# A change to a kernel

A Trainium2 kernel in Tile for eight cores. Each change is traced through the code before it is run; then its result is given, and at the end why.

## The inputs

From the reference program:

~~~python
kernel_name = 'mk_vit_tower_d1_tok_img2048_r4_ff6c5d'
~~~

The reference program's inputs, by name, type and shape, before any split over the cores:

~~~text
x: bfloat16 [16, 192, 64, 2]
L0_tok_log_dt: bfloat16 [192]
L0_tok_B_ri: bfloat16 [192, 64, 2]
L0_tok_inv_A_real: bfloat16 [192, 64]
L0_tok_A_imag: bfloat16 [192, 64]
L0_attn_Wq: bfloat16 [512, 512]
L0_attn_Wk: bfloat16 [512, 512]
L0_attn_Wv: bfloat16 [512, 1024]
L0_attn_Wg: bfloat16 [512, 1024]
L0_attn_Wo: bfloat16 [1024, 512]
L0_attn_g_norm_weight: bfloat16 [128]
L0_ffn_W_gate: bfloat16 [16, 512]
L0_ffn_W_qkv: bfloat16 [1536, 512]
~~~

## The kernel

This version passes the check below.

~~~python
import numpy as np
import ml_dtypes
import concourse.bass as bass
import concourse.tile as tile
from concourse import mybir
from concourse.libnrt import PhysicalAddress, get_dma_mask_from_physical, logical_to_physical_core_id
F32 = mybir.dt.float32
BF = mybir.dt.bfloat16
ALU = mybir.AluOpType
ACTF = mybir.ActivationFunctionType
AX = mybir.AxisListType
NCORES = 8
TL = 24
T = 192
HID = 512
GROUPS = [list(range(8))]
MAGIC = 12582912.0
TWO_PI = 6.283185
INV_2PI = float(1.0 / (2.0 * np.pi))
ORDER = [int(c) for c in "0000000001121212121200120211112121221222221"]
SQA = (0, 1)
LMIN, LMAX = 1.0e-20, 1.0e30
LJ = (1.0, 0.0, 128.0, 256.0, 384.0)
KSCALE = float(1.0 / np.sqrt(32.0))
def input_shard_spec():
    ax = ("core_a", "core_b", "hbm")
    return {
        "x": (None, ax, None, None),
        "L0_tok_log_dt": (ax,),
        "L0_ffn_W_qkv": (ax, None),
        "L0_tok_B_ri": (ax, None, None),
        "L0_tok_inv_A_real": (ax, None),
        "L0_tok_A_imag": (ax, None),
    }
def _bf(a):
    return np.ascontiguousarray(a.astype(ml_dtypes.bfloat16))
def _consts():
    p = np.arange(128)
    c = {}
    c["ident"] = np.eye(128, dtype=np.float32)
    c["nident"] = -np.eye(128, dtype=np.float32)
    swap = np.zeros((128, 128), np.float32)
    for m in range(128):
        swap[(m // 64) * 64 + ((m % 64) + 32) % 64, m] = 1.0
    c["swap"] = swap
    c["ones512"] = np.full((128, 128), 1.0 / 512, np.float32)
    c["m0"] = (p[None, :] >= p[:, None]).astype(np.float32)
    c["m2"] = c["m0"] * (p[None, :] // 64 == p[:, None] // 64)
    c["ones128"] = np.full((128, 128), 1.0 / 128, np.float32)
    sb = np.zeros((128, 16), np.float32)
    for h in range(32):
        sb[h, h % 16] = 128.0
    c["selb"] = sb
    c["iota"] = np.tile(np.arange(16, dtype=np.float32)[None], (128, 1))
    names = ["ident", "nident", "ones512", "swap", "m0", "m2", "ones128", "selb", "iota"]
    offs, o = {}, 0
    for n in names:
        offs[n] = (o, c[n].shape[1])
        o += c[n].shape[1]
    cst = _bf(np.concatenate([c[n] for n in names], 1))
    bm = np.zeros((96, 5 * TL + TL * 128), np.float32)
    for g in range(3):
        for t in range(TL):
            for j, l in enumerate(LJ):
                bm[g * 32 + t, j * TL + t] = l
            bm[g * 32 + t, 5 * TL + t * 128:5 * TL + (t + 1) * 128] = np.arange(128)
    bm[24] = 1.0
    bmat = _bf(bm)
    li = np.zeros((128, 5, 64), np.float32)
    li[24, 3] = 0.25
    lhs0 = _bf(li.reshape(128, 320))
    d = np.arange(64)
    inv_freq = 1.0 / 10000.0 ** (np.arange(0, 64, 2) / 64.0)
    t = np.arange(T)
    fr = t[None, :] * inv_freq[d % 32][:, None]
    cos, sin = np.cos(fr), np.sin(fr) * np.where(d < 32, -1.0, 1.0)[:, None]
    rt = np.zeros((128, 4, 4, T), np.float64)
    for h in range(8):
        l2 = np.log2(1.0 - 2.0 ** (-5.0 - h))
        gq = 2.0 ** (l2 * t) / 8.0
        gk = 2.0 ** (-l2 * t)
        r = slice((h % 2) * 64, (h % 2) * 64 + 64)
        rt[r, 0, h // 2] = cos * gq
        rt[r, 1, h // 2] = sin * gq
        rt[r, 2, h // 2] = cos * gk
        rt[r, 3, h // 2] = sin * gk
    rope = _bf(rt.reshape(128, 4 * 4 * T).astype(np.float32))
    return cst, offs, bmat, rope, lhs0
def kernel(tc, ins, outs):
    nc = tc.nc
    out = outs[0]
    V, S, G, PE = nc.vector, nc.scalar, nc.gpsimd, nc.tensor
    cst_np, offs, bmat_np, rope_np, lhs0_np = _consts()
    cst_d = nc.inline_tensor(cst_np, name="k_cst")
    bmat_d = nc.inline_tensor(bmat_np, name="k_bmat")
    rope_d = nc.inline_tensor(rope_np, name="k_rope")
    lhs0_d = nc.inline_tensor(lhs0_np, name="k_lhs0")
    ic_np = np.zeros((128, 2), np.float32)
    ic_np[64:, 0] = 1.0
    ic_np[:64, 1] = 1.0
    ic_d = nc.inline_tensor(ic_np, name="k_ic")
    from contextlib import ExitStack
    with ExitStack() as es:
        cp = es.enter_context(tc.tile_pool(name="cp", bufs=1))
        es2 = ExitStack()
        sp_ = es2.enter_context(tc.tile_pool(name="ssm", bufs=1))
        pools = {"ps": es2.enter_context(tc.tile_pool(name="ps", bufs=8, space=bass.MemoryType.PSUM))}
        def bank(dt=F32):
            return pools["ps"].tile([128, 512 if dt == F32 else 1024], dt, name="bk" if dt == F32 else "bkb", tag="bk")
        def pair():
            return bank()[:, 0:384].rearrange("p (j t) -> p j t", j=2)
        warm = sp_.tile([128, 512], BF, name="warm")
        V.memset(warm[:], 0.0)
        wps = bank()
        for i in range(11):
            PE.matmul(out=wps[:], lhsT=warm[:, 0:128], rhs=warm[:], start=True, stop=True)
        S.preload_act_table_set("natural_log_exp_and_others")
        ldt = sp_.tile([TL, 1], BF, name="ldt")
        nc.sync.dma_start(out=ldt[:], in_=ins["L0_tok_log_dt"][:].rearrange("(t o) -> t o", o=1))
        prm = sp_.tile([TL, 2, 64], BF, name="prm")
        nc.sync.dma_start(out=prm[:, 1, :], in_=ins["L0_tok_inv_A_real"][:, :])
        nc.sync.dma_start(out=prm[:, 0, :], in_=ins["L0_tok_A_imag"][:, :])
        NB = 5 * TL + TL * 128
        bmat = sp_.tile([128, NB], BF, name="bmat")
        V.memset(bmat[96:128, :], 0.0)
        nc.sync.dma_start(out=bmat[0:96, 0:1144], in_=bmat_d[:, 0:1144])
        lhs = sp_.tile([128, 320], BF, name="lhs")
        nc.sync.dma_start(out=lhs[:], in_=lhs0_d[:, :])
        nc.sync.dma_start(out=bmat[0:96, 1144:], in_=bmat_d[:, 1144:])
        cst = cp.tile([128, cst_np.shape[1]], BF, name="cst")
        nc.sync.dma_start(out=cst[:, 0:384], in_=cst_d[:, 0:384])
        bri = sp_.tile([TL, 64, 2], BF, name="bri")
        nc.gpsimd.dma_start(out=bri[:], in_=ins["L0_tok_B_ri"][:, :, :])
        ic = sp_.tile([128, 2], F32, name="ic")
        nc.gpsimd.dma_start(out=ic[:], in_=ic_d[:, :])
        cx = sp_.tile([128, 3, 128], BF, name="cx")
        xf = ins["x"][:, :, :, :].rearrange("c t n r -> (c t) (n r)")
        nc.sync.dma_start(out=cx[:], in_=xf.rearrange("(k p) f -> p k f", p=128))
        eps = cp.tile([128, 1], F32, name="eps")
        G.memset(eps[:], 1e-5)
        def cc(name, rows=128):
            o, n = offs[name]
            return cst[0:rows, o:o + n]
        rope = cp.tile([128, 4, 4, T], BF, name="rope")
        wq = cp.tile([128, 4, 512], BF, name="wq")
        wkk = cp.tile([128, 4, 512], BF, name="wkk")
        wv = cp.tile([128, 4, 1024], BF, name="wv")
        wg = cp.tile([128, 4, 1024], BF, name="wg")
        wo = cp.tile([128, 8, 512], BF, name="wo")
        gt = [cp.tile([128, 8, 512], BF, name=f"gath{i}") for i in range(3)]
        wfT = cp.tile([128, 24, 4, 64], BF, name="wfT")
        wfq = cp.tile([128, 4, 512], BF, name="wfq")
        wsend = cp.tile([128, 832], BF, name="wsend")
        wgT = wsend[:, 768:832].rearrange("p (a c) -> p a c", a=4)
        gnw = cp.tile([128, 1], BF, name="gnw")
        def ld(t, n):
            nc.sync.dma_start(out=t[:], in_=ins[n][:, :].rearrange("(k p) f -> p k f", p=128))
        ld(wq, "L0_attn_Wq")
        ld(wkk, "L0_attn_Wk")
        wf0 = sp_.tile([128, 512], BF, name="wf0")
        nc.sync.dma_start(out=wf0[:], in_=ins["L0_ffn_W_qkv"][0:128, :])
        wf1 = sp_.tile([64, 512], BF, name="wf1")
        nc.sync.dma_start(out=wf1[:], in_=ins["L0_ffn_W_qkv"][128:192, :])
        wgate = sp_.tile([16, 512], BF, name="wgate")
        nc.sync.dma_start(out=wgate[:], in_=ins["L0_ffn_W_gate"][:, :])
        nc.sync.dma_start(out=cst[:, 384:], in_=cst_d[:, 384:])
        nc.sync.dma_start(out=rope[:], in_=rope_d[:, :].rearrange("p (w m t) -> p w m t", w=4, m=4))
        ld(wg, "L0_attn_Wg")
        ld(wv, "L0_attn_Wv")
        nc.sync.dma_start(out=gnw[:], in_=ins["L0_attn_g_norm_weight"][:].rearrange("(p o) -> p o", o=1))
        ident = cc("ident")
        recvn = [cp.tile([128, 8, 4 * TL], BF, name=f"recvn{b}") for b in range(2)]
        recvh = [cp.tile([128, 8, 4 * TL], BF, name=f"recvh{b}") for b in range(2)]
        es4 = ExitStack()
        col0 = es4.enter_context(tc.collective(replica_groups=GROUPS, shared_outs=[x[:] for x in recvn + recvh] + [wfT[:]], sems=5))
        def transpose_w():
            tp = bank(BF)
            o = tp[:, 0:768].rearrange("p (j a c) -> p j a c", j=3, a=4)
            for a in range(4):
                sl = slice(a * 128, (a + 1) * 128)
                PE.transpose(out=o[:, 0:2, a], in_=wf0[:, sl], identity=ident)
                PE.transpose(out=o[:, 2, a], in_=wf1[:, sl], identity=ident[0:64, 0:64])
                PE.transpose(out=tp[:, 768 + a * 16:768 + (a + 1) * 16], in_=wgate[:, sl], identity=ident[0:16, 0:16])
            return tp
        def actset(n):
            S.preload_act_table_set(n)
        dt = sp_.tile([TL, 1], F32, name="dt")
        S.activation(out=dt[:], in_=ldt[:], func=ACTF.Exp)
        ea = sp_.tile([TL, 64], F32, name="ea")
        S.activation(out=ea[:], in_=prm[:, 1, :], func=ACTF.Exp)
        src = sp_.tile([TL, 2, 64], F32, name="src")
        V.tensor_scalar(out=src[:, 0, :], in0=ea[:], scalar1=dt[:], scalar2=-1.0, op0=ALU.mult, op1=ALU.mult)
        u0 = sp_.tile([TL, 64], F32, name="u0")
        V.tensor_scalar(out=u0[:], in0=prm[:, 0, :], scalar1=dt[:], scalar2=INV_2PI, op0=ALU.mult, op1=ALU.mult)
        ur = sp_.tile([TL, 64], F32, name="ur")
        V.tensor_scalar(out=ur[:], in0=u0[:], scalar1=MAGIC, scalar2=-MAGIC, op0=ALU.add, op1=ALU.add)
        V.tensor_tensor(out=src[:, 1, :], in0=u0[:], in1=ur[:], op=ALU.subtract)
        def put(r, s3, eng):
            l5 = lhs[r:r + TL, :].rearrange("p (s n) -> p s n", n=64)
            if eng is V:
                V.tensor_copy(out=l5[:, 2:5], in_=s3[:, 1, :].unsqueeze(1).broadcast_to([TL, 3, 64]))
            else:
                S.activation(out=l5[:, 0:2], in_=s3[:, 0, :].unsqueeze(1).broadcast_to([TL, 2, 64]), func=ACTF.Copy)
        hi = sp_.tile([TL, 2, 64], BF, name="hi")
        V.tensor_copy(out=hi[:], in_=src[:])
        r1 = sp_.tile([TL, 2, 64], F32, name="r1")
        V.tensor_tensor(out=r1[:], in0=src[:], in1=hi[:], op=ALU.subtract)
        mid = sp_.tile([TL, 2, 64], BF, name="mid")
        V.tensor_copy(out=mid[:], in_=r1[:])
        lo = sp_.tile([TL, 2, 64], BF, name="lo")
        V.tensor_tensor(out=lo[:], in0=r1[:], in1=mid[:], op=ALU.subtract)
        for r, t_ in ((0, hi), (32, mid), (64, lo)):
            put(r, t_, S)
            put(r, t_, V)
        lhr, lhu, lhv = lhs[:, 0:128], lhs[:, 128:256], lhs[:, 192:320]
        def gm(a, b_, nm, op=ALU.mult):
            o = sp_.tile([TL, 64], F32, name=nm)
            G.tensor_tensor(out=o[:], in0=a, in1=b_, op=op)
            return o
        Ai, Br, Bi = prm[:, 0, :], bri[:, :, 0], bri[:, :, 1]
        a2s = gm(Ai, Ai, "a2s")
        e2s = gm(ea[:], ea[:], "e2s")
        den = gm(e2s[:], a2s[:], "den", ALU.add)
        rden = sp_.tile([TL, 64], F32, name="rden")
        rcp = V.reciprocal(out=rden[:], in_=den[:])
        x1 = gm(Bi, Ai, "x1")
        x2 = gm(Br, ea[:], "x2")
        n1 = gm(x1[:], x2[:], "n1", ALU.subtract)
        x3 = gm(Br, Ai, "x3")
        x4 = gm(Bi, ea[:], "x4")
        n2 = gm(x3[:], x4[:], "n2", ALU.add)
        nrden = sp_.tile([TL, 64], F32, name="nrden")
        G.tensor_scalar(out=nrden[:], in0=rden[:], scalar1=-1.0, scalar2=1.0, op0=ALU.mult, op1=ALU.mult)
        strip = sp_.tile([TL, 7, 64], F32, name="strip")
        G.tensor_tensor(out=strip[:, 1, :], in0=n1[:], in1=rden[:], op=ALU.mult)
        for blks, n_, rd in (((2, 6), n2, rden), ((0, 4), n2, nrden), ((3, 5), n1, nrden)):
            for k in blks:
                G.tensor_tensor(out=strip[:, k, :], in0=n_[:], in1=rd[:], op=ALU.mult)
        sthi = sp_.tile([TL, 7, 64], BF, name="sthi")
        G.tensor_copy(out=sthi[:], in_=strip[:])
        stlo = sp_.tile([TL, 7, 64], BF, name="stlo")
        G.tensor_tensor(out=stlo[:], in0=strip[:], in1=sthi[:], op=ALU.subtract)
        NS = 5 * TL
        spt = bank()
        for x, lw in enumerate((lhu, lhv)):
            PE.matmul(out=spt[:, x * NS:(x + 1) * NS], lhsT=lw, rhs=bmat[:, 0:NS], start=True, stop=True)
        rsm = sp_.tile([128, 2 * NS], BF, name="rsm")
        V.tensor_scalar(out=rsm[:], in0=spt[:, 0:2 * NS], scalar1=MAGIC, scalar2=-MAGIC, op0=ALU.add, op1=ALU.add)
        for x, lw in enumerate((lhu, lhv)):
            PE.matmul(out=spt[:, x * NS:(x + 1) * NS], lhsT=lw, rhs=bmat[:, 0:NS], start=True, stop=False)
            PE.matmul(out=spt[:, x * NS:(x + 1) * NS], lhsT=cc("nident"), rhs=rsm[:, x * NS:(x + 1) * NS], start=False, stop=True)
        spr = bank()
        PE.matmul(out=spr[:, 0:NS], lhsT=lhr, rhs=bmat[:, 0:NS], start=True, stop=True)
        Ds = sp_.tile([128, NS], F32, name="Ds")
        S.activation(out=Ds[:], in_=spr[:, 0:NS], func=ACTF.Exp)
        NCH, CT = 6, 4
        D = sp_.tile([128, TL * 128], BF, name="D")
        E2 = sp_.tile([128, TL, 128], BF, name="E2")
        vps = []
        lastD = None
        Cs = sp_.tile([128, 2, 16, TL], BF, name="Cs")
        tbl = sp_.tile([128, 2, 4, TL], F32, name="tbl")
        def c_tables():
            cps = bank(BF)[:, 0:768].rearrange("p (w x) -> p w x", w=2)
            for w in range(2):
                for k in range(3):
                    lw = cx[:, k, :].rearrange("p (n r) -> p r n", r=2)[:, w, :]
                    for s2 in range(2):
                        PE.transpose(out=cps[s2 * 64:(s2 + 1) * 64, w, k * 128:(k + 1) * 128], in_=lw, identity=ident)
            return cps
        def c_copy(w):
            o = Cs[:, w, :, :].rearrange("p (b d) t -> p d b t", b=2)
            return S.activation(out=o, in_=cps[:, w].rearrange("p (d b t) -> p d b t", d=8, b=2), func=ACTF.Copy)
        def rp_(ch):
            c0 = NS + ch * 512
            rp = bank()
            PE.matmul(out=rp[:], lhsT=lhr, rhs=bmat[:, c0:c0 + 512], start=True, stop=True)
            return S.activation(out=D[:, ch * 512:(ch + 1) * 512], in_=rp[:], func=ACTF.Exp)
        def vp_(ch):
            vp = bank()
            c0 = NS + ch * 512
            PE.matmul(out=vp[:], lhsT=lhu, rhs=bmat[:, c0:c0 + 512], start=True, stop=True)
            rb = sp_.tile([128, 512], BF, name="rb", bufs=3)
            with tc.issue_after(rcp.ins):
                V.tensor_scalar(out=rb[:], in0=vp[:], scalar1=MAGIC, scalar2=-MAGIC, op0=ALU.add, op1=ALU.add)
            vps.append((vp, rb))
        def sub_(ch):
            vp, rb = vps[ch]
            c0 = NS + ch * 512
            PE.matmul(out=vp[:], lhsT=lhu, rhs=bmat[:, c0:c0 + 512], start=True, stop=False)
            PE.matmul(out=vp[:], lhsT=cc("nident"), rhs=rb[:], start=False, stop=True)
        for ch in range(NCH):
            vp_(ch)
            lastD = rp_(ch)
            if ch >= 2:
                sub_(ch - 2)
        sub_(NCH - 2)
        sub_(NCH - 1)
        tp8 = bank()
        for k, st in enumerate((0, 1, 5, 4, 5, 4, 2, 3)):
            for part in (sthi, stlo):
                PE.matmul(out=tp8[:, k * TL:(k + 1) * TL], lhsT=part[:, st:st + 2, :].rearrange("p s n -> p (s n)"), rhs=ident[0:TL, 0:TL], start=(part is sthi), stop=(part is stlo))
        cps = c_tables()
        wtp = transpose_w()
        with tc.issue_after(lastD.ins):
            actset("silu_and_others")
            ss = sp_.tile([128, 2, 5, TL], F32, name="ss")
            S.activation(out=ss[:].rearrange("p x j t -> p (x j t)"), in_=spt[:, 0:2 * NS], func=ACTF.Sin, scale=TWO_PI)
            X = sp_.tile([128, 2, 5, TL], F32, name="X")
            V.tensor_tensor(out=X[:], in0=ss[:], in1=Ds[:].rearrange("p (j t) -> p j t", j=5).unsqueeze(1).broadcast_to([128, 2, 5, TL]), op=ALU.mult)
            Xp = sp_.tile([128, 2, TL], F32, name="Xp")
            V.tensor_tensor(out=Xp[:], in0=X[:, :, 0, :], in1=ic[:].unsqueeze(2).broadcast_to([128, 2, TL]), op=ALU.subtract)
            V.tensor_scalar(out=tbl[:].rearrange("p x k t -> p (x k t)"), in0=tp8[:, 0:8 * TL], scalar1=2.0, scalar2=None, op0=ALU.mult)
            pr = sp_.tile([128, 2, 4, TL], F32, name="pr")
            V.tensor_tensor(out=pr[:], in0=tbl[:], in1=Xp[:].unsqueeze(2).broadcast_to([128, 2, 4, TL]), op=ALU.mult)
            cf = sp_.tile([128, 4, TL], F32, name="cf")
            V.tensor_tensor(out=cf[:], in0=pr[:, 0], in1=pr[:, 1], op=ALU.add)
            y1 = sp_.tile([128, 2, 4, TL], F32, name="y1")
            V.tensor_tensor(out=y1[:], in0=X[:, 0, 1:5, :].unsqueeze(1).broadcast_to([128, 2, 4, TL]), in1=cf[:, 0:2].unsqueeze(2).broadcast_to([128, 2, 4, TL]), op=ALU.mult)
            y2 = sp_.tile([128, 2, 4, TL], F32, name="y2")
            V.tensor_tensor(out=y2[:], in0=X[:, 1, 1:5, :].unsqueeze(1).broadcast_to([128, 2, 4, TL]), in1=cf[:, 2:4].unsqueeze(2).broadcast_to([128, 2, 4, TL]), op=ALU.mult)
            YW = sp_.tile([128, 2, 4, TL], BF, name="YW")
            V.tensor_tensor(out=YW[:], in0=y1[:], in1=y2[:], op=ALU.add)
            LCH = 3
            lt = TL // LCH
            tsl = [slice(ch * lt, (ch + 1) * lt) for ch in range(LCH)]
            P12 = [[sp_.tile([128, 4, 16, lt], BF, name=f"P{ch}{w}") for w in range(2)] for ch in range(LCH)]
            def coef(ch):
                for w in range(2):
                    lastC = V.tensor_tensor(out=P12[ch][w][:], in0=Cs[:, w, :, tsl[ch]].unsqueeze(1).broadcast_to([128, 4, 16, lt]), in1=YW[:, w, :, tsl[ch]].unsqueeze(2).broadcast_to([128, 4, 16, lt]), op=ALU.mult)
                return lastC
            sns = []
            def sine(ch):
                sn = sp_.tile([128, 512], BF, name="sn", bufs=6)
                sns.append(sn)
                r = S.activation(out=sn[:], in_=vps[ch][0][:], func=ACTF.Sin, scale=TWO_PI)
                for _ in range(1 if ch < 1 else 0):
                    PE.matmul(out=spt[:], lhsT=warm[:, 0:128], rhs=sn[:], start=True, stop=True)
                return r
            def e2_(ch, eng):
                return eng.tensor_tensor(out=E2[:, ch * CT:(ch + 1) * CT, :].rearrange("p t b -> p (t b)"), in0=sns[ch][:], in1=D[:, ch * 512:(ch + 1) * 512], op=ALU.mult)
            sine(0)
            sine(1)
            for ch in range(2, NCH):
                lastS = sine(ch)
            with tc.issue_after(lastS.ins):
                c_copy(0)
                lastS = c_copy(1)
            for ch in (0, 1, 2, 5):
                lastP = e2_(ch, G)
            coef(0)
            e2_(3, V)
            lastC = coef(1)
            with tc.issue_after(lastC.ins):
                e2_(4, V)
            coef(2)
        sh = cp.tile([128, 16, 4, TL], BF, name="sh")
        sn_ = cp.tile([128, 16, 4, TL], BF, name="snrm")
        with tc.issue_after(lastS.ins):
            actset("natural_log_exp_and_others")
            kpss = []
            for ch in range(LCH):
                kps = bank()
                kpss.append(kps)
                for tt in range(lt):
                    for w in range(2):
                        PE.matmul(out=kps[:, tt * 64:(tt + 1) * 64], lhsT=E2[:, ch * lt + tt, :], rhs=P12[ch][w][:, :, :, tt].rearrange("p a c -> p (a c)"), start=(w == 0), stop=(w == 1))
                S.activation(out=sh[:, :, :, tsl[ch]].rearrange("p c a t -> p t a c"), in_=kps[:].rearrange("p (t a c) -> p t a c", t=lt, a=4), func=ACTF.Copy)
            hcs, vss = [], []
            def center(ch):
                ts = tsl[ch]
                mp = bank()
                for a in range(4):
                    r = PE.matmul(out=mp[:, 0:128], lhsT=cc("ones512"), rhs=sh[:, :, a, ts], start=(a == 0), stop=(a == 3))
                hc = sp_.tile([128, 16, 4, lt], BF, name="hc", bufs=3)
                V.tensor_tensor(out=hc[:], in0=sh[:, :, :, ts], in1=mp[:, 0:128].rearrange("p (c t) -> p c t", c=16).unsqueeze(2).broadcast_to([128, 16, 4, lt]), op=ALU.subtract)
                hcs.append(hc)
                if ch:
                    return r
                if ch == 0:
                    PE.matmul(out=kpss[0][:], lhsT=warm[:, 0:128], rhs=hc[:].rearrange("p c a t -> p (c a t)"), start=True, stop=True)
            def square(ch):
                hc = hcs[ch]
                sq = sp_.tile([128, 16, 4, lt], BF, name="sq", bufs=3)
                if ch in SQA:
                    S.activation(out=sq[:], in_=hc[:], func=ACTF.Square)
                else:
                    V.tensor_tensor(out=sq[:], in0=hc[:], in1=hc[:], op=ALU.mult)
                vp = bank()
                for a in range(4):
                    PE.matmul(out=vp[:, 0:128], lhsT=cc("ones512"), rhs=sq[:, :, a, :], start=(a == 0), stop=(a == 3))
                vss.append(vp)
            for ch in range(LCH):
                lastM = center(ch)
            with tc.issue_after(lastM.ins):
                for ch in range(LCH):
                    square(ch)
            lnvs, lastL = [None] * LCH, lastS
            def lnvar(ch):
                lnvs[ch] = sp_.tile([128, 128], F32, name="lnv", bufs=3)
                return S.activation(out=lnvs[ch][:], in_=vss[ch][:, 0:128], func=ACTF.Ln, bias=eps[:])
            def norm(ch):
                rstd = sp_.tile([128, 16, lt], BF, name="rstd", bufs=3)
                r = S.activation(out=rstd[:].rearrange("p c t -> p (c t)"), in_=lnvs[ch][:], func=ACTF.Exp, scale=-0.5)
                V.tensor_tensor(out=sn_[:, :, :, tsl[ch]], in0=hcs[ch][:], in1=rstd[:].unsqueeze(2).broadcast_to([128, 16, 4, lt]), op=ALU.mult)
                for _ in range(2 if ch < 2 else 5):
                    PE.matmul(out=kpss[0][:], lhsT=warm[:, 0:128], rhs=sn_[:, :, :, tsl[ch]].rearrange("p c a t -> p (c a) t"), start=True, stop=True)
                return r
            for f, ch in ((lnvar, 0), (lnvar, 1), (norm, 0), (norm, 1), (lnvar, 2), (norm, 2)):
                with tc.issue_after(lastL.ins):
                    lastL = f(ch)
        with tc.issue_after(lastL.ins):
            actset("silu_and_others")
            S.activation(out=wsend[:], in_=wtp[:, 0:832], func=ACTF.Copy)
        xs = [(recvn[0], sn_, 0), (recvn[1], sn_, 1), (recvh[0], sh, 0), (recvh[1], sh, 1)]
        for (dst, sr, b), sem in zip(xs, col0.sems):
            col0.remote_dma_broadcast_einops(dst[:], sr[:, b * 8:(b + 1) * 8].rearrange("p d a t -> p d (a t)"), remote_sem=sem, rearrange="R p S f -> S p R f")
        col0.remote_dma_broadcast_einops(wfT[:].rearrange("p (r j) a c -> p r (j a c)", j=3), wsend[:, 0:768], remote_sem=col0.sems[4], repeat="R p f -> S p R f")
        col0.wait_inc(col0.sems[4], 16, acquire=[wfT[:]])
        for (dst, sr, b), sem in zip(xs, col0.sems):
            col0.wait_inc(sem, 16, acquire=[dst[:]])
        es4.close()
        es2.close()
        wks = [es.enter_context(tc.tile_pool(name=f"wk{u}", bufs=1, reuse_waits="tile")) for u in range(3)]
        pss = [es.enter_context(tc.tile_pool(name=f"ps{u}", bufs=(3, 3, 2)[u], space=bass.MemoryType.PSUM, reuse_waits="tile")) for u in range(3)]
        ksz = [cp.tile([128, 4, 128], BF, name=f"ksz{u}") for u in range(3)]
        vsa = [cp.tile([128, 33], BF, name=f"vsa{u}") for u in range(3)]
        p2f = cp.tile([128, 4224], BF, name="p2f")
        p2x = p2f[:].rearrange("p (b x) -> p b x", x=2112)[:, :, 0:2048].rearrange("p b (h z q) -> p h b z q", z=2, q=64)[:, :, :, 0, :]
        p2m = [p2f[:, b * 2048:(b + 1) * 2048].rearrange("p (h q) -> p h q", q=128) for b in range(2)]
        with tc.issue_after(lastP.ins):
            for u in range(3):
                G.memset(ksz[u][:], 0.0)
                G.memset(vsa[u][:, 32:33], 1.0)
            G.memset(p2f[:], 0.0)
        zgs = [cp.tile([128, 8, 128], BF, name=f"zg{u}") for u in range(3)]
        hns = [cp.tile([128, 4, 128], BF, name=f"hn{u}") for u in range(3)]
        hrs = [cp.tile([128, 4, 128], BF, name=f"hr{u}") for u in range(3)]
        def load_h(eng, dst, src, b):
            v = src[b][:].rearrange("p r (a t) -> p a r t", a=4)
            m, t = dst[b], dst[2][:, :, b * 64:(b + 1) * 64]
            eng.tensor_copy(out=m[:, :, 0:120].rearrange("p a (r t) -> p a r t", r=5), in_=v[:, :, 0:5, :])
            eng.tensor_copy(out=m[:, :, 120:128], in_=v[:, :, 5, 0:8])
            eng.tensor_copy(out=t[:, :, 0:16], in_=v[:, :, 5, 8:24])
            return eng.tensor_copy(out=t[:, :, 16:64].rearrange("p a (r t) -> p a r t", r=2), in_=v[:, :, 6:8, :])
        def bk4():
            return bank()[:].rearrange("p (m t) -> p m t", m=4)
        def proj(dst, w, col0, rhs, evac):
            for mq in range(dst.shape[1] // 4):
                pt = bk4()
                for j in range(4):
                    c = col0 + (mq * 4 + j) * 128
                    for a in range(4):
                        PE.matmul(out=pt[:, j], lhsT=w[:, a, c:c + 128], rhs=rhs[:, a, :], start=(a == 0), stop=(a == 3))
                r = evac(dst[:, mq * 4:mq * 4 + 4, :], pt)
            return r
        def acopy(o, i):
            return S.activation(out=o, in_=i, func=ACTF.Copy)
        def gate(u):
            return proj(zgs[u], wg, 0, hns[u], lambda o, i: S.activation(out=o, in_=i, func=ACTF.Silu))
        def rot(u, x, w, m=slice(0, 4)):
            if u < 2:
                return x, rope[:, w, :, 0:128]
            return x.rearrange("p m (b t) -> p m b t", b=2), rope[:, w, :, 128:192].unsqueeze(2).broadcast_to([128, 4, 2, 64])
        def qk(u):
            wk = wks[u]
            roped = []
            for wi, wt in ((0, wq), (2, wkk)):
                qb = wk.tile([128, 4, 128], BF, name="qb", tag="t15", bufs=3)
                r1 = wk.tile([128, 4, 128], BF, name="r1", tag="t15", bufs=3)
                r2 = wk.tile([128, 4, 128], BF, name="r2", tag="t15", bufs=3)
                proj(qb, wt, 0, hns[u], acopy)
                pt = bk4()
                for m in range(4):
                    PE.matmul(out=pt[:, m], lhsT=cc("swap"), rhs=qb[:, m, :], start=True, stop=True)
                x, tb = rot(u, qb[:], wi)
                (V if u == 0 else G).tensor_tensor(out=rot(u, r1[:], wi)[0], in0=x, in1=tb, op=ALU.mult)
                x, tb = rot(u, pt, wi + 1)
                V.tensor_tensor(out=rot(u, r2[:], wi)[0], in0=x, in1=tb, op=ALU.mult)
                ro = cp.tile([128, 4, 128], BF, name=f"ro{wi}_{u}")
                V.tensor_tensor(out=ro[:], in0=r1[:], in1=r2[:], op=ALU.add)
                roped.append(ro)
            return roped
        qks, vss_ = [None] * 3, [None] * 3
        safe = cp.tile([128, 4], BF, name="safe")
        flags = cp.tile([128, 2, 48], BF, name="flags")
        rcs = cp.tile([128, 3, 2, 8], F32, name="rcs")
        safes = cp.tile([128, 8, 4], BF, name="safes")
        again, lasts = [], []
        guard = (cp.tile([128, 128], F32, name="kq"), cp.tile([128, 128], F32, name="qk_"), cp.tile([128, 16], F32, name="nm"),
                 cp.tile([128, 4], F32, name="xm"), cp.tile([128, 4, 128], F32, name="sc"), cp.tile([128, 2, 16], BF, name="nh"),
                 cp.tile([32, 16, 128], BF, name="nT"))
        def true_max(u, p0, fq, mask):
            kq, qk_, nm, xm, sc, nh, nT = guard
            BIG = 1.0e30
            V.tensor_scalar(out=kq[:], in0=mask, scalar1=BIG, scalar2=-BIG, op0=ALU.mult, op1=ALU.add)
            tp = bank(BF)
            PE.transpose(out=tp[:, 0:128], in_=mask, identity=ident)
            V.tensor_scalar(out=qk_[:], in0=tp[:, 0:128], scalar1=BIG, scalar2=-BIG, op0=ALU.mult, op1=ALU.add)
            for m in range(4):
                pt = bk4()
                PE.matmul(out=pt, lhsT=fq[:, m, :], rhs=ksz[u][:], start=True, stop=True)
                V.tensor_tensor(out=sc[:], in0=pt, in1=qk_[:].unsqueeze(1).broadcast_to([128, 4, 128]), op=ALU.add)
                V.tensor_reduce(out=nm[:, m * 4:m * 4 + 4], in_=sc[:], axis=AX.X, op=ALU.max)
                if u == 2:
                    pt = bk4()
                    for b in range(2):
                        r = slice(b * 64, b * 64 + 64)
                        PE.matmul(out=pt[r], lhsT=fq[:, m, r], rhs=ksz[b][:], start=True, stop=True)
                    V.tensor_reduce(out=xm[:], in_=pt, axis=AX.X, op=ALU.max)
                    V.tensor_tensor(out=nm[:, m * 4:m * 4 + 4], in0=nm[:, m * 4:m * 4 + 4], in1=xm[:], op=ALU.max)
            V.tensor_scalar(out=nh[:, 0], in0=nm[:], scalar1=-1.0, scalar2=None, op0=ALU.mult)
            V.tensor_tensor(out=nm[:], in0=nm[:], in1=nh[:, 0], op=ALU.add)
            V.tensor_scalar(out=nh[:, 1], in0=nm[:], scalar1=-1.0, scalar2=None, op0=ALU.mult)
            tp = bank(BF)
            PE.transpose(out=tp[0:32, 0:128], in_=nh[:].rearrange("p i h -> p (i h)"), identity=ident)
            V.tensor_tensor(out=nT[:], in0=tp[0:32, 0:128].unsqueeze(1).broadcast_to([32, 16, 128]), in1=cc("selb", 32).unsqueeze(2).broadcast_to([32, 16, 128]), op=ALU.mult)
            def less_max(g):
                o = bank()[:]
                PE.matmul(out=o, lhsT=cc("ones128", 32), rhs=nT[:, g::4, :], start=True, stop=False)
                return o
            for g in range(4):
                if u == 2:
                    pt = less_max(g).rearrange("p (m b t) -> p m b t", m=4, b=2)
                    for b in range(2):
                        PE.matmul(out=pt[:, :, b], lhsT=ksz[b][:, g, :], rhs=fq[:, :, b * 64:b * 64 + 64], start=False, stop=(b == 1))
                    S.activation(out=p2x[:, g::4], in_=pt, func=ACTF.Exp)
                pt = less_max(g).rearrange("p (m q) -> p m q", m=4)
                PE.matmul(out=pt, lhsT=ksz[u][:, g, :], rhs=fq[:], start=False, stop=True)
                V.tensor_tensor(out=sc[:], in0=pt, in1=kq[:].unsqueeze(1).broadcast_to([128, 4, 128]), op=ALU.add)
                S.activation(out=p0[:, g::4, :], in_=sc[:], func=ACTF.Exp)
        def unit(u):
            wk, hn, zg = wks[u], hns[u], zgs[u]
            mask = cc("m0" if u < 2 else "m2")
            mask4 = mask.unsqueeze(1).broadcast_to([128, 4, 128])
            qks[u] = qr, kr = qk(u)
            p0 = wk.tile([128, 16, 128], BF, name="p0")
            if u == 2:
                G.memset(p0[:], 0.0)
            yield
            v = cp.tile([128, 1024], BF, name=f"v{u}")
            vss_[u] = v
            for n in range(2):
                vp = bank()
                for a in range(4):
                    PE.matmul(out=vp[:], lhsT=hn[:, a, :], rhs=wv[:, a, n * 512:(n + 1) * 512], start=(a == 0), stop=(a == 3))
                acopy(v[:, n * 512:(n + 1) * 512], vp[:])
            yield
            s0 = wk.tile([128, 2, 4, 128], BF, name="s0", tag="tA")
            s2 = wk.tile([128, 2, 4, 2, 64], BF, name="s2", tag="s2") if u == 2 else None
            for e in range(2):
                r = slice(e * 64, e * 64 + 64)
                pt = bk4()
                for m in range(4):
                    PE.matmul(out=pt[:, m], lhsT=kr[r, m, :], rhs=qr[r, m, :], start=True, stop=True)
                V.tensor_tensor(out=s0[:, e], in0=pt, in1=mask4, op=ALU.mult)
                if u == 2:
                    pt = bank()[:].rearrange("p (m b t) -> p m b t", m=4, b=2)
                    for m in range(4):
                        for b in range(2):
                            PE.matmul(out=pt[:, m, b], lhsT=qks[b][1][r, m, :], rhs=qr[r, m, b * 64:(b + 1) * 64], start=True, stop=True)
                    acopy(s2[:, e], pt)
            yield
            z = wk.tile([128, 8, 128], BF, name="z", tag="z")
            osqs = []
            for hh in range(2):
                pt = bk4()
                for j in range(4):
                    h = hh * 4 + j
                    e, m = h % 2, h // 2
                    hs = slice(h * 128, (h + 1) * 128)
                    PE.matmul(out=pt[:, j], lhsT=v[:, hs], rhs=s0[:, e, m, :], start=True, stop=(u < 2))
                    if u == 2:
                        for b in range(2):
                            PE.matmul(out=pt[:, j, b * 64:(b + 1) * 64], lhsT=vss_[b][:, hs], rhs=s2[:, e, m, b, :], start=False, stop=(b == 1))
                osq = wk.tile([128, 4, 128], BF, name=f"osq{hh}")
                S.activation(out=osq[:], in_=pt, func=ACTF.Square)
                V.tensor_tensor(out=z[:, hh * 4:hh * 4 + 4, :], in0=pt, in1=zg[:, hh * 4:hh * 4 + 4, :], op=ALU.mult)
                osqs.append(osq)
            z2 = wk.tile([128, 8, 128], BF, name="z2", tag="tA")
            for hh in range(2):
                ms = bank()
                PE.matmul(out=ms[:], lhsT=cc("ones128"), rhs=osqs[hh][:].rearrange("p j t -> p (j t)"), start=True, stop=True)
                lnm = wk.tile([128, 512], F32, name="lnm", tag="f2")
                S.activation(out=lnm[:], in_=ms[:], func=ACTF.Ln, bias=eps[:])
                rms = wk.tile([128, 512], BF, name=f"rms{hh}")
                S.activation(out=rms[:], in_=lnm[:], func=ACTF.Exp, scale=-0.5)
                V.tensor_tensor(out=z2[:, hh * 4:hh * 4 + 4, :].rearrange("p j t -> p (j t)"), in0=rms[:], in1=z[:, hh * 4:hh * 4 + 4, :].rearrange("p j t -> p (j t)"), op=ALU.mult)
            yield
            yield
            xp = bank()
            for a in range(4):
                PE.matmul(out=xp[:, a * 128:(a + 1) * 128], lhsT=hrs[u][:, a, :], rhs=ident, start=(a == 0), stop=False)
            for h in range(8):
                PE.matmul(out=xp[:], lhsT=z2[:, h, :], rhs=wo[:, h, :], start=False, stop=(h == 7))
            x2 = wk.tile([128, 512], F32, name="x2")
            st = wk.tile([128, 6], F32, name="st")
            V.bn_stats(out=st[:], in_=xp[:])
            acopy(x2[:], xp[:])
            ag = wk.tile([128, 2], F32, name="ag")
            V.bn_aggr(out=ag[:], in_=st[:])
            lv = wk.tile([128, 1], F32, name="lv")
            S.activation(out=lv[:], in_=ag[:, 1:2], func=ACTF.Ln, bias=eps[:])
            rsd = wk.tile([128, 1], F32, name="rsd")
            S.activation(out=rsd[:], in_=lv[:], func=ACTF.Exp, scale=-0.5)
            xn = wk.tile([128, 512], BF, name="xn", tag="t15", bufs=3)
            V.tensor_scalar(out=xn[:], in0=x2[:], scalar1=ag[:, 0:1], scalar2=rsd[:], op0=ALU.subtract, op1=ALU.mult)
            tp = bank(BF)
            for a in range(4):
                PE.transpose(out=tp[:, a * 128:(a + 1) * 128], in_=xn[:, a * 128:(a + 1) * 128], identity=ident)
            xnT = wk.tile([128, 4, 128], BF, name="xnT")
            V.tensor_copy(out=xnT[:].rearrange("p a c -> p (a c)"), in_=tp[:, 0:512])
            yield
            gp = bank()
            for a in range(4):
                PE.matmul(out=gp[:, 0:16], lhsT=xnT[:, a, :], rhs=wgT[:, a, :], start=(a == 0), stop=(a == 3))
            mx = wk.tile([128, 8], F32, name="mx")
            V.max(out=mx[:], in_=gp[:, 0:16])
            mi = wk.tile([128, 8], mybir.dt.uint32, name="mi")
            V.max_index(out=mi[:], in_max=mx[:], in_values=gp[:, 0:16])
            mif = wk.tile([128, 1], F32, name="mif")
            V.tensor_copy(out=mif[:], in_=mi[:, 0:1])
            ind = wk.tile([128, 2, 16], F32, name="ind")
            V.tensor_scalar(out=ind[:, 0], in0=cc("iota"), scalar1=mif[:], scalar2=KSCALE, op0=ALU.is_equal, op1=ALU.mult)
            V.tensor_scalar(out=ind[:, 1], in0=cc("iota"), scalar1=mif[:], scalar2=None, op0=ALU.is_equal)
            nmx = wk.tile([128, 1], F32, name="nmx")
            V.tensor_scalar(out=nmx[:], in0=mx[:, 0:1], scalar1=-1.0, scalar2=None, op0=ALU.mult)
            eg = wk.tile([128, 16], F32, name="eg")
            esum = wk.tile([128, 1], F32, name="esum")
            S.activation(out=eg[:], in_=gp[:, 0:16], func=ACTF.Exp, bias=nmx[:], accum_out=esum[:])
            top = wk.tile([128, 1], F32, name="top")
            V.reciprocal(out=top[:], in_=esum[:])
            yield
            def cross(m0):
                use(0)
                for m in (m0, m0 + 1):
                    pt = bank()[:].rearrange("p (g b t) -> p g b t", g=4, b=2)
                    for g in range(4):
                        for b in range(2):
                            PE.matmul(out=pt[:, g, b], lhsT=ksz[b][:, g, :], rhs=fq[:, m, b * 64:(b + 1) * 64], start=True, stop=True)
                    S.activation(out=p2x[:, m * 4:m * 4 + 4], in_=pt, func=ACTF.Exp)
            sel = []
            for w in range(2):
                pt = bank()
                for a in range(4):
                    PE.matmul(out=pt[:], lhsT=xnT[:, a, :], rhs=wfT[:, (w + 1) * 8:(w + 2) * 8, a, :], start=(a == 0), stop=(a == 3))
                mk = wk.tile([128, 32, 16], BF, name=f"mk{w}", tag="t15", bufs=3)
                V.tensor_tensor(out=mk[:], in0=pt[:].rearrange("p (h d) -> p d h", h=16), in1=ind[:, w].unsqueeze(1).broadcast_to([128, 32, 16]), op=ALU.mult)
                sl = wk.tile([128, 32], BF, name=f"sel{w}")
                if w == 0:
                    with nc.allow_low_precision("one nonzero term"):
                        V.tensor_reduce(out=sl[:], in_=mk[:], axis=AX.X, op=ALU.add)
                else:
                    with nc.allow_low_precision("one nonzero term"):
                        for n in (8, 4, 2, 1):
                            G.tensor_tensor(out=sl[:].unsqueeze(2) if n == 1 else mk[:, :, 0:n], in0=mk[:, :, 0:n], in1=mk[:, :, n:2 * n], op=ALU.add)
                    G.tensor_scalar(out=vsa[u][:, 0:32], in0=sl[:], scalar1=top[:], scalar2=1.0, op0=ALU.mult, op1=ALU.mult)
                sel.append(sl)
                yield
                if w == 0:
                    fq = wk.tile([128, 4, 128], BF, name="fq")
                    proj(fq, wfq, 0, xnT, acopy)
                    yield
                if u == 2:
                    cross(2 * w)
                    yield
            tp = bank(BF)
            PE.transpose(out=tp[0:32, 0:128], in_=sel[0][:], identity=ident)
            for g in range(4):
                r = slice(g * 32, g * 32 + 32)
                (V.tensor_copy(out=ksz[u][r, g, :], in_=tp[0:32, 0:128]) if "sad"[u] == 'd' or ("sad"[u] == 's' and g % 2 == 0) else acopy(ksz[u][r, g, :], tp[0:32, 0:128]))
            yield
            again.append((u, p0, fq, x2))
            pv, send = attend(u, p0, x2)
            for m in range(4):
                if u == 2:
                    if m % 2:
                        use(2)
                        pt = bank()[:].rearrange("p (h t) -> p h t", h=8)
                        for h in range(8):
                            for b in range(2):
                                r = slice(b * 64, b * 64 + 64)
                                PE.matmul(out=pt[r, h], lhsT=ksz[2][:, h % 4, r], rhs=fq[:, m - 1 + h // 4, r], start=True, stop=True)
                        e2 = wk.tile([128, 8, 64], BF, name="e2", tag="z" if m == 1 else "s2")
                        S.activation(out=e2[:], in_=pt, func=ACTF.Exp)
                        for b in range(2):
                            r = slice(b * 64, b * 64 + 64)
                            V.tensor_tensor(out=p0[r, m * 4 - 4:m * 4 + 4, r], in0=e2[r], in1=cc("m0")[r, r].unsqueeze(1).broadcast_to([64, 8, 64]), op=ALU.mult)
                        if m == 1:
                            use(1)
                            pv(0)
                    continue
                pt = bk4()
                for g in range(4):
                    PE.matmul(out=pt[:, g], lhsT=ksz[u][:, g, :], rhs=fq[:, m, :], start=True, stop=True)
                pc = p0[:, m * 4:m * 4 + 4, :]
                S.activation(out=pc, in_=pt, func=ACTF.Exp)
                V.tensor_tensor(out=pc, in0=pc, in1=mask4, op=ALU.mult)
                if m % 2:
                    yield
            if u < 2:
                pv(0)
            else:
                use(1)
            pv(1)
            send(cols[0])
            if u == 2:
                fm = wk.tile([128, 1], BF, name="fm")
                V.tensor_scalar(out=flags[:, 0], in0=rcs[:].rearrange("p u h x -> p (u h x)"), scalar1=1.0 / LMAX, scalar2=None, op0=ALU.is_ge)
                V.tensor_scalar(out=flags[:, 1], in0=rcs[:].rearrange("p u h x -> p (u h x)"), scalar1=1.0 / LMIN, scalar2=None, op0=ALU.is_le)
                V.tensor_reduce(out=fm[:], in_=flags[:], axis=AX.XY, op=ALU.min)
                bp = bank()
                PE.matmul(out=bp[:, 0:4], lhsT=cc("ones128"), rhs=fm[:].broadcast_to([128, 4]), start=True, stop=True)
                V.tensor_scalar(out=safe[:], in0=bp[:, 0:4], scalar1=1.0, scalar2=None, op0=ALU.is_ge)
                col = cols[0]
                col.remote_dma_broadcast_einops(safes[:], safe[:], remote_sem=col.sems[5], repeat="R p f -> S p R f")
                col.wait_inc(col.sems[5], 16, acquire=[safes[:]])
            yield
        def to_rank0(col, u, pieces):
            for arm in tc.SwitchCoreId([mybir.EngineType.Pool, mybir.EngineType.SP], n=128):
                base = arm.logical - arm.logical % NCORES
                phys = [logical_to_physical_core_id(base + r, arm.node_id_4) for r in range(NCORES)]
                me = arm.logical % NCORES
                to = PhysicalAddress.from_phys(phys[0], node_id=arm.node_id_4)
                masks = [get_dma_mask_from_physical(p, phys[0]) for p in phys]
                for i, (src, dst, sem) in enumerate(pieces):
                    if me == 0:
                        col.wait_inc(sem, sum(bin(m).count("1") for m in masks[1:]), acquire=[dst])
                    else:
                        col.remote_dma(dst[:, me, :], src, remote_sem=sem, pid=to.pnc, routing_id=to.rid, dma_engine_mask=masks[me])
                if me == 0:
                    for i, (src, dst, sem) in enumerate(pieces):
                        store(u, i, dst, slice(0, 8))
        od = out[:, :, :].rearrange("(r b) t f -> b t r f", b=2)
        def attend(u, p0, x2, ots_=None):
            wk = wks[u]
            yn = wk.tile([128, 512], F32, name="yn", tag="f2")
            npc = 2 if u else 1
            w = 512 // npc
            dsts = [gt[u][:].rearrange("p r f -> p (r f)")[:, i * 8 * w:(i + 1) * 8 * w].rearrange("p (r f) -> p r f", r=8) for i in range(npc)]
            ots = ots_ or [d[:, 0, :] for d in dsts]
            def pv(hh):
                yp = bank()
                for j in range(8):
                    h = hh * 8 + j
                    o = yp[:, j * 33:j * 33 + 33]
                    PE.matmul(out=o, lhsT=p0[:, h, :], rhs=vsa[u][:], start=True, stop=(u < 2))
                    if u == 2:
                        for b in range(2):
                            PE.matmul(out=o, lhsT=p2m[b][:, h, :], rhs=vsa[b][:], start=False, stop=(b == 1))
                yv = yp[:, 0:264].rearrange("p (h d) -> p h d", d=33)
                rc = rcs[:, u, hh].unsqueeze(2)
                V.reciprocal(out=rc, in_=yv[:, :, 32:33])
                V.tensor_tensor(out=yn[:, hh * 256:(hh + 1) * 256].rearrange("p (h d) -> p h d", d=32), in0=yv[:, :, 0:32], in1=rc.broadcast_to([128, 8, 32]), op=ALU.mult)
                if hh + npc >= 2:
                    i = hh + npc - 2
                    f = slice(i * w, (i + 1) * w)
                    lasts.append((V if u == 2 else G).tensor_tensor(out=ots[i], in0=yn[:, f], in1=x2[:, f], op=ALU.add))
            def send(col=None):
                if col is not None:
                    to_rank0(col, u, [(ots[i], dsts[i], col.sems[2 * u - 1 + i if u else 0]) for i in range(npc)])
                    return
                with tc.collective(replica_groups=GROUPS, shared_outs=[gt[u][:]], sems=npc) as col:
                    for i in range(npc):
                        col.remote_dma_broadcast_einops(dsts[i], ots[i], remote_sem=col.sems[i], repeat="R p f -> S p R f")
                    for i in range(npc):
                        col.wait_inc(col.sems[i], 16, acquire=[dsts[i]])
                for i in range(npc):
                    store(u, i, dsts[i], slice(0, 8), G)
            return pv, send
        def store(u, i, src, r, eng=nc.sync):
            w = src.shape[2]
            f = slice(i * w, (i + 1) * w)
            if u < 2:
                eng.dma_start(out=od[u, 0:128, r, f], in_=src)
            else:
                for b in range(2):
                    eng.dma_start(out=od[b, 128:192, r, f], in_=src[b * 64:(b + 1) * 64])
        def use(u):
            pools["ps"] = pss[u]
        gens = [unit(u) for u in range(3)]
        load_h(V, hns, recvn, 0)
        lastH = load_h(V, hns, recvn, 1)
        with tc.issue_after(lastH.ins):
            V.memset(wo[:, 0, 0:1], 0.0)
        ld(wo, "L0_attn_Wo")
        load_h(G, hrs, recvh, 0)
        load_h(G, hrs, recvh, 1)
        gnf = cp.tile([128, 1], F32, name="gnf")
        G.tensor_copy(out=gnf[:], in_=gnw[:])
        for h in range(8):
            G.tensor_scalar(out=wo[:, h, :], in0=wo[:, h, :], scalar1=gnf[:], scalar2=1.0, op0=ALU.mult, op1=ALU.mult)
        use(0)
        next(gens[0])
        gate(0)
        use(1)
        gate(1)
        use(2)
        lastG = gate(2)
        with tc.issue_after(lastG.ins):
            actset("natural_log_exp_and_others")
            use(0)
            next(gens[0])
            for a in range(4):
                G.tensor_copy(out=wfq[:, a, :].rearrange("p (j c) -> p j c", j=8), in_=wfT[:, 0:8, a, :])
            es3 = ExitStack()
            cols = [es3.enter_context(tc.collective(replica_groups=GROUPS, shared_outs=[g[:] for g in gt] + [safes[:]], sems=6))]
            nst = [1, 0, 0]
            def step(u):
                use(0 if u == 2 and nst[2] >= 6 else u)
                nst[u] += 1
                next(gens[u], None)
            for u in ORDER:
                step(u)
            es3.close()
            with tc.issue_after(lasts[4].ins):
                allsafe = cp.tile([1, 1], mybir.dt.int32, name="allsafe")
                V.tensor_reduce(out=allsafe[:], in_=safes[0:1], axis=AX.XY, op=ALU.min)
            rv = nc.values_load(allsafe[:], min_val=0, max_val=1)
            with tc.If(rv < 1):
                for u, p0, fq, x2 in again[:]:
                    use(u)
                    true_max(u, p0, fq, cc("m0" if u < 2 else "m2"))
                for u, p0, fq, x2 in again[:]:
                    use(u)
                    n = 2 if u else 1
                    pv, send = attend(u, p0, x2, [wks[u].tile([128, 512 // n], BF, name=f"ot{i}")[:] for i in range(n)])
                    pv(0)
                    pv(1)
                    send()
~~~

## The check

Each version is built for the chip and then run in the instruction-level simulator with its race detector on. The run must end, and the outputs must be finite and agree with the reference within bounds. A version can fail by a data race, a semaphore race, a deadlock, NaN or inf, wrong values, a read of memory that it has not written, or a refusal by the build. The simulator fills memory that was never written with NaN and refuses most reads of bytes that still belong to an earlier tile. Tile gives a tile its slot at its first write; tiles of one tag take their slots in the order in which the code first writes them, while other ready work may be reordered; a deadlock over slots is found when the kernel is built.

## Change 1, to the kernel above

~~~diff
--- before.py
+++ after.py
@@ -17,7 +17,7 @@
 MAGIC = 12582912.0
 TWO_PI = 6.283185
 INV_2PI = float(1.0 / (2.0 * np.pi))
-ORDER = [int(c) for c in "0000000001121212121200120211112121221222221"]
+ORDER = [int(c) for c in "0000000001121212121200120211112122212212221"]
 SQA = (0, 1)
 LMIN, LMAX = 1.0e-20, 1.0e30
 LJ = (1.0, 0.0, 128.0, 256.0, 384.0)
@@ -661,9 +661,6 @@
                     fq = wk.tile([128, 4, 128], BF, name="fq")
                     proj(fq, wfq, 0, xnT, acopy)
                     yield
-                if u == 2:
-                    cross(2 * w)
-                    yield
             tp = bank(BF)
             PE.transpose(out=tp[0:32, 0:128], in_=sel[0][:], identity=ident)
             for g in range(4):
@@ -672,24 +669,29 @@
             yield
             again.append((u, p0, fq, x2))
             pv, send = attend(u, p0, x2)
-            for m in range(4):
-                if u == 2:
-                    if m % 2:
-                        use(2)
-                        pt = bank()[:].rearrange("p (h t) -> p h t", h=8)
-                        for h in range(8):
-                            for b in range(2):
-                                r = slice(b * 64, b * 64 + 64)
-                                PE.matmul(out=pt[r, h], lhsT=ksz[2][:, h % 4, r], rhs=fq[:, m - 1 + h // 4, r], start=True, stop=True)
-                        e2 = wk.tile([128, 8, 64], BF, name="e2", tag="z" if m == 1 else "s2")
-                        S.activation(out=e2[:], in_=pt, func=ACTF.Exp)
-                        for b in range(2):
-                            r = slice(b * 64, b * 64 + 64)
-                            V.tensor_tensor(out=p0[r, m * 4 - 4:m * 4 + 4, r], in0=e2[r], in1=cc("m0")[r, r].unsqueeze(1).broadcast_to([64, 8, 64]), op=ALU.mult)
-                        if m == 1:
-                            use(1)
-                            pv(0)
-                    continue
+            def own(i):
+                use(2)
+                pt = bank()[:].rearrange("p (h t) -> p h t", h=8)
+                for h in range(8):
+                    for b in range(2):
+                        r = slice(b * 64, b * 64 + 64)
+                        PE.matmul(out=pt[r, h], lhsT=ksz[2][:, h % 4, r], rhs=fq[:, 2 * i + h // 4, r], start=True, stop=True)
+                e2 = wk.tile([128, 8, 64], BF, name="e2", tag="s2" if i else "z")
+                S.activation(out=e2[:], in_=pt, func=ACTF.Exp)
+                for b in range(2):
+                    r = slice(b * 64, b * 64 + 64)
+                    V.tensor_tensor(out=p0[r, i * 8:i * 8 + 8, r], in0=e2[r], in1=cc("m0")[r, r].unsqueeze(1).broadcast_to([64, 8, 64]), op=ALU.mult)
+            if u == 2:
+                cross(0)
+                yield
+                own(0)
+                yield
+                own(1)
+                cross(2)
+                yield
+                use(1)
+                pv(0)
+            for m in range(4 if u < 2 else 0):
                 pt = bk4()
                 for g in range(4):
                     PE.matmul(out=pt[:, g], lhsT=ksz[u][:, g, :], rhs=fq[:, m, :], start=True, stop=True)
~~~

### Trace

1. The hunks in diff order.
 - `ORDER`: still 43 digits. The tail after the first 30 goes from `2121221222221` to `2122212212221`. It decides which generator is traced when.
 - `if u == 2: cross(2 * w); yield` leaves the `w` loop, so unit 2 loses two yields there. It touches `p2f`, pool `pss[0]`, `fq`, `ksz[0]` and `ksz[1]`.
 - The unit 2 arm of the `m` loop becomes `own(i)` (bank of `pss[2]`, `e2` on tags `z`/`s2`, `p0`). A new sequence runs cross(0), own(0), own(1), cross(2) and pv(0) with three yields. The `m` loop becomes `range(4 if u < 2 else 0)`.

2. Where do the generators stand after the first 30 digits? Before the loop, `next(gens[0])` ran twice, so unit 0 stands after `v`. The nine leading zeros carry it through s0, z2, the empty yield, xnT, top, sel0, fq, sel1 and the `ksz[0]` write. Digits 21 and 22 run its `m` loop, and digit 25 runs pv and send. Unit 1 steps at digits 10, 11, 13, 15, 17, 19, 23, 27, 28, 29 and 30. The eleventh of these is its `ksz[1]` write. Unit 2 steps at 12, 14, 16, 18, 20, 24 and 26, seven steps, and stands after `top`.

3. The new tail by hand.
 - 31: unit 2 sel0. 32: unit 1 m=0,1. 33: unit 2 `fq`.
 - 34: unit 2 sel1 and `vsa[2]`. 35: unit 2 `ksz[2]`. 36: unit 1 m=2,3.
 - 37: unit 2 `again.append`, `attend`, cross(0). 38: own(0).
 - 39: unit 1 pv(0), pv(1), send.
 - 40: unit 2 own(1), cross(2). 41: unit 2 pv(0), pv(1), send, flags.
 - 42 and 43 run past the ends with `next(gens[u], None)`.

 Every unit reaches its send before `es3.close()`.

4. Can `cross` now read a `ksz[b]` still holding only the memset zeros? `ksz[0]` is written at digit 9 and `ksz[1]` at digit 30, while cross(0) is traced at 37. The dependencies follow that order. `fq` comes at 33. The reads find finished data.

5. Do the indices of `own` match those it replaces? The old m took 1 and 3. `fq[:, m - 1 + h // 4, r]` gave bases 0 and 2, and `2 * i` gives 0 and 2. The old `p0` slice `m * 4 - 4:m * 4 + 4` was 0:8 and 8:16, and `i * 8:i * 8 + 8` is the same. The `e2` tag was `z` for m=1, and i=0 gives `z`; i=1 gives `s2`. Both halves of unit 2 are still covered.

6. Does pv(0) read heads whose probabilities are not yet written? It uses h = 0..7 of `p0[:, h, :]` and `p2m[b][:, h, :]`. own(0) writes `p0` heads 0..7. cross(0) covers m=0,1, so `p2x[:, 0:8]`. For b=0, head h is at h*128..h*128+63 of `p2f`; for b=1 it is at 2112+h*128, which is `p2m[1]` columns 64..127. The other halves keep `G.memset(p2f[:], 0.0)`. pv(1) uses h = 8..15 from own(1) and cross(2), both at digit 40, before 41. The `p0` blocks off the diagonal come from unit 2's `G.memset(p0[:], 0.0)`. No head is missing.

7. Does a one-slot tag form a cycle? In `wks[2]`, tag `z` holds `z`, whose last readers are the `z2` products, then `e2` of own(0). Tag `s2` holds `s2`, read by the matmuls into `pt[:, j, ...]`, then `e2` of own(1). Both earlier readers are traced by digit 18, and they need nothing from `e2`. `e2` takes 8*64*2 = 1024 bytes, within the 2048 of `z` and of `s2`. `yn` on `f2` follows the two `lnm` tiles, first written in pv(0). Tag `t15` sees xn, mk0, mk1 in the old order. There is no cycle.

8. Which PSUM pool does each step take? `use(0 if u == 2 and nst[2] >= 6 else u)` gives unit 2 pool 0 from its seventh step. `own` sets pool 2, `cross` sets pool 0, and `use(1)` stands before pv(0) and again before pv(1). After own(0) leaves pool 2 selected, digit 39 begins with `use(1)`, so unit 1 takes its own pool. At digit 40 the order is pool 2, then pool 0. Each bank is filled by matmuls and drained by one reader (Exp in both `own` and `cross`), which needs no later bank. Three, three and two slots suffice.

9. Do start flags in one bank disturb each other? In `own`, sixteen matmuls with `start=True, stop=True` write `pt[r, h]`: 64 partitions by 64 columns each. The Trainium skill's PSUM page says `first_mm` clears bits, not data, over bank and quadrants. No group here accumulates further, so clearing costs nothing. The operands are those of the removed lines.

10. Does the order of sends or of `lasts` shift? Unit 0 appends one entry at 25, unit 1 appends two at 39, and unit 2 appends two at 41. `lasts[4]` is still unit 2's final add, behind which `allsafe` waits. Sends stay 0, 1, 2, with semaphores 0, then 1 and 2, then 3 and 4, and `sems[5]` for `safes`. All cores trace the same order. Non-zero ranks only send in their arms, so rank 0's `wait_inc` cannot be starved by the move. `again` stays ordered 0, 1, 2.

11. Are the closures sound? `cross` and `own` contain no yield. `fq`, `p0`, `wk` and `pv` are bound before digit 37, and `pt`, `r` and `e2` are local to `own`. For units 0 and 1 `own` is defined but not called, and their `m` loop keeps 4 trips. No name is unbound.

12. Forecast: the change re-times the same arithmetic. The riskiest new access is pv(0) of unit 2 over `p0` and `p2m` at digit 41. It is closed by own(0) at 38 and cross(0) at 37, with `ksz[1]` written at 30. No fault remains, so a pass is expected.

Verdict before the run: it passes the check (chance of passing: 93 in 100).

### Result

The version passed the check.

## Why change 1 passed

A near version read memory that it had not written, or went out of bounds:

~~~text
concourse.bass_interp.WorkerFailure: Worker process crashed during simulation: 1 (exit code 1), 5 (exit code 1), 7 (exit code 1), 8 (exit code 1)
Worker 1 raised RuntimeError: Attempt to read data for sbuf tensor rcs_577 (id: 123) accessed memory that's partially uninitialized
(The other workers' errors are in this exception's `raised`, and on stderr.)
~~~

From that version to this one (the hunks that bear on the fault; 2 others are left out):

~~~diff
--- before.py
+++ after.py
@@ -18,5 +18,5 @@
 TWO_PI = 6.283185
 INV_2PI = float(1.0 / (2.0 * np.pi))
-ORDER = [int(c) for c in "0000000001121212121200120211112122122222211"]
+ORDER = [int(c) for c in "0000000001121212121200120211112122212212221"]
 SQA = (0, 1)
 LMIN, LMAX = 1.0e-20, 1.0e30
~~~

The tightest place is the guard at the end of unit 2. The two `V.tensor_scalar` calls that write `flags[:, 0]` and `flags[:, 1]` read all of `rcs`, and `V.reciprocal(out=rc, ...)` in each unit's pv(0) and pv(1) writes that unit's part. Python traces these lines as `ORDER` steps the generators, so a read traced before its writer gets no dependency on it.

Unit 1 has eleven steps in the first 30 digits. Digits 32 and 36 run its `m` loop, and digit 39 runs its pv(0), pv(1) and send. Unit 0's pv is at 25. Unit 2 writes its own part and reads `rcs` at 41. The `1` at digit 39 of the new `ORDER` is what keeps this right.

The near version's tail is `2122122222211`. Its `1`s fall at 32, 35, 42 and 43, so unit 1's pv, its third step there, comes at 42, while unit 2's steps end at 41 with the flags already traced. `rcs[:, 1]` then has no writer traced before that read, and the message names `rcs_577` as "partially uninitialized". The rule comes from the code's trace order and the message. On a chip that read would feed stale bytes into `safe` (not run).

The trace in hindsight. The forecast was right. Step 3 decided it: unit 1's "pv(0), pv(1), send" at 39 stands before unit 2's "flags" at 41, and both recount correctly. The trace never asked who writes `rcs[:, 1]` before `flags` reads it. Step 10 checked the order of sends, `lasts` and `again`, not that of the writes to `rcs`, and step 12 named `p0` and `p2m` as the riskiest access, where the near version broke on `rcs`.

Step 11 is false in part: "`fq`, `p0`, `wk` and `pv` are bound before digit 37". `pv` is bound in digit 37 itself, by `pv, send = attend(u, p0, x2)`, ahead of its call at 41.

Step 8's "one reader" holds for `own` and `cross`, but the bank of pv has two, `V.reciprocal` and the product into `yn`. The pass bears out what steps 7 and 8 conclude about slots.

To carry over. When a change reorders a list that steps several generators, recount the step in which each one writes a tile they share, and check that the step reading the whole tile comes after all of them.
